# A change to a kernel

A Trainium2 kernel in raw Bass. Each change is traced through the code before it is run; then its result is given, and at the end why.

## The inputs

From the reference program:

~~~python
kernel_name = 'mk_conv_seq_d1_conv_nchw256_r2_2ba782'
_drawn_inputs = setup_inputs
def setup_inputs(seed: int=0):
    np.random.seed(seed)
    _w = jnp.asarray
    def _rec_inputs():
        import jax
        import jax.numpy as jnp
        _gk = jax.random.key(seed)
        x = -0.0002928 + 1 * jax.random.normal(jax.random.fold_in(_gk, 1), (4, 128, 32, 32), jnp.float32)
        return x
    x = _rec_inputs()
    def _L0_conv_setup():
        import jax, jax.numpy as jnp
        import numpy as np
        GN_GROUPS = 8
        GN_EPS = 1e-05
        def _group_norm(x, w, b):
            B, C, H, W = x.shape
            g = x.reshape(B, GN_GROUPS, C // GN_GROUPS, H * W)
            mean = g.mean(axis=(2, 3), keepdims=True)
            var = g.var(axis=(2, 3), keepdims=True)
            g = (g - mean) * jax.lax.rsqrt(var + GN_EPS)
            h = g.reshape(B, C, H * W)
            return h * w[None, :, None] + b[None, :, None]
        key = jax.random.key(seed)
        ks = jax.random.split(key, 11)
        B, C, H, W = (4, 128, 32, 32)
        s = 1.0 / np.sqrt(C)
        inp = {'x': jax.random.normal(ks[0], (B, C, H, W), dtype=jnp.float32), 'gn_w': jnp.ones((C,), jnp.float32), 'gn_b': jnp.zeros((C,), jnp.float32), 'qw': jax.random.normal(ks[1], (C, C), jnp.float32) * s, 'qb': jnp.zeros((C,), jnp.float32), 'kw': jax.random.normal(ks[2], (C, C), jnp.float32) * s, 'kb': jnp.zeros((C,), jnp.float32), 'vw': jax.random.normal(ks[3], (C, C), jnp.float32) * s, 'vb': jnp.zeros((C,), jnp.float32), 'pw': jax.random.normal(ks[4], (C, C), jnp.float32) * s, 'pb': jnp.zeros((C,), jnp.float32)}
        return inp
    _L0_conv_all = _L0_conv_setup()
    _L0_conv_in = {k: v for k, v in _L0_conv_all.items() if k in ('gn_w', 'gn_b', 'qw', 'qb', 'kw', 'kb', 'vw', 'vb', 'pw', 'pb')}
    del _L0_conv_all
    return {'x': x, 'L0_conv_gn_w': _L0_conv_in['gn_w'], 'L0_conv_gn_b': _L0_conv_in['gn_b'], 'L0_conv_qw': _L0_conv_in['qw'], 'L0_conv_qb': _L0_conv_in['qb'], 'L0_conv_kw': _L0_conv_in['kw'], 'L0_conv_kb': _L0_conv_in['kb'], 'L0_conv_vw': _L0_conv_in['vw'], 'L0_conv_vb': _L0_conv_in['vb'], 'L0_conv_pw': _L0_conv_in['pw'], 'L0_conv_pb': _L0_conv_in['pb']}
def setup_inputs(seed=0):
    import zlib
    import numpy as np
    out = dict(_drawn_inputs(seed))
    spreads = {'L0_conv_gn_w': (1.0, 0.2),
     'L0_conv_gn_b': (0.0, 0.1),
     'L0_conv_qb': (0.0, 0.734),
     'L0_conv_kb': (0.0, 0.8),
     'L0_conv_vb': (0.0, 0.1),
     'L0_conv_pb': (0.0, 0.1)}
    factors = {}
    for name, (base, spread) in spreads.items():
        noise = np.random.default_rng([zlib.crc32(name.encode()), seed]).standard_normal(out[name].shape)
        drawn = base * np.exp(spread * noise) if base else spread * noise
        out[name] = jnp.asarray(drawn.astype(out[name].dtype))
    for name, factor in factors.items():
        out[name] = (out[name] * factor).astype(out[name].dtype)
    return out
~~~

## The kernel

This version passes the check below. Parts that the changes do not touch are left out, as marked.

~~~python
from contextlib import ExitStack
import concourse.bass as bass
from concourse import mybir
from concourse.alu_op_type import AluOpType as ALU
F32 = mybir.dt.float32
F32R = mybir.dt.float32r
ACT = mybir.ActivationFunctionType
P = 128
Q = 32
NQ = P // Q
GROUPS = 8
EPS = 1e-5
BANK = 512
GC = 4
VSPLIT = (3, 3, 2)
SETS = (2, 2, 4, 4, 4, 4, 4, 4, 2, 2)
FIRST_UNIT_STEPS = (3, 5, 7, 9)
LAG = 7
def build(nc, x, vectors, weights, out):
    B, C, N = x.shape
    CH = N // P
    KT = N // P
    CQ = GC * Q
    HALVES = N // BANK
    PT = KT // 2
    VP = len(VSPLIT)
    VFIRST = [sum(VSPLIT[:k]) for k in range(VP)]
    SCALE = float(C) ** -0.5
    CPG = C // GROUPS
    STEPS = B * CH
    L = B - 1
    NS = len(SETS)
    LS = NS - 1
    FIRST = [sum(SETS[:k]) for k in range(NS)]
    DIRECT = FIRST[LS]
    SPREAD_BY_DMA = NS - 2
    UW = 2 * CQ
    PN = 2 * P
    PW1 = P + 1
    assert B == 4 and C == P and HALVES == 2 and CH == 8 and KT == CH and sum(VSPLIT) == KT
    with ExitStack() as ctx:
        def sb(name, shape, dt=F32):
            return ctx.enter_context(nc.sbuf_tensor(name, shape, dt))
        def psum(name, shape):
            return ctx.enter_context(nc.psum_tensor(name, shape, F32))
        def sem(name):
            return ctx.enter_context(nc.semaphore(name))
        def set_of(c):
            n = max(k for k in range(NS) if FIRST[k] <= c)
            return n, c - FIRST[n]
        def is_direct(c):
            return c < SETS[0] or c >= DIRECT
        def direct_number(c):
            return c if c < SETS[0] else c - DIRECT + SETS[0]
        def columns(n):
            b, i = FIRST[n] // CH, FIRST[n] % CH
            return b, slice(P * i, P * (i + SETS[n]))
        def divided_in(c):
            for n in range(1, NS):
                last = FIRST[n] - 1
                if c == (FIRST_UNIT_STEPS[last] + (2 if n == 1 else 1) if last < GC else last + LAG + 1):
                    return n - 1
            return None
        w_in = sb("w_in", [P, 4, P])
        QW, KW, PW, VW = range(4)
        cols = sb("cols", [P, 6])
        GNW, GNB, QB, KB, VB, PB = range(6)
        ident = sb("ident", [P, P])
# ... lines 69 to 96 left out
        rden = sb("rden", [P, 2, GC])
        rden_rows = sb("rden_rows", [GC, 2, P])
        rden_bc = sb("rden_bc", [P, 2, BANK])
        xb = sb("xb", [P, B, N])
# ... lines 101 to 104 left out
        row_store = nc.dram_tensor("row_store", [SPREAD_BY_DMA, BANK], F32, kind="Internal").ap()
        S = psum("S", [P, 2, N])
        ACC = psum("ACC", [P, 2, BANK])
        A0 = psum("A0", [P, BANK])
        A1 = psum("A1", [P, BANK])
        sums = [A0[:, 0:PN]] + [ACC[:, n % 2, 0:P * SETS[n]] for n in range(1, LS)] + [S[:, 1, 0:PN]]
        PROD_V, PROD_ROW, PROD_G, PROD_C, PROD_B = 0, P, P + 1, P + 2, P + 3
        product_a = S[:, 0, 0:P]
        x0_loaded = [sem(f"x0_loaded{f}") for f in range(HALVES)]
# ... lines 114 to 118 left out
        cvar_ready, gvar_psum, gvar_ready, rstd_ready = map(sem, ("cvar_ready", "gvar_psum", "gvar_ready", "rstd_ready"))
# ... lines 120 to 123 left out
        g_psum, g_hi_ready, g_lo_ready = map(sem, ("g_psum", "g_hi_ready", "g_lo_ready"))
        v_psum, v_ready, row_ready = map(sem, ("v_psum", "v_ready", "row_ready"))
        xb_ready = sem("xb_ready")
        scores_psum, rowmin_ready, probs_ready, blocks_ready = map(sem, ("scores_psum", "rowmin_ready", "probs_ready", "blocks_ready"))
        moved = [[sem(f"moved{k}_{a}") for a in range(NQ)] for k in range(2)]
        MOVED = 16 * NQ
        part_done = sem("part_done")
        rden_ready, rows_psum, rows_ready, rows_stored = map(sem, ("rden_ready", "rows_psum", "rows_ready", "rows_stored"))
        rows_spread = [sem(f"rows_spread{k}") for k in range(2)]
        bc_psum, bc_ready = map(sem, ("bc_psum", "bc_ready"))
        normed_ready, out_ready, tail_out_ready, stored = map(sem, ("normed_ready", "out_ready", "tail_out_ready", "stored"))
        tp_psum = sem("tp_psum")
        pair_ready = [sem(f"pair_ready{f}") for f in range(HALVES)]
        def moved_view(n):
            return pT[:, n % 2, 0:SETS[n] * N].rearrange("p (a t n) -> p a t n", a=NQ, t=KT)
        def blocks_view(n):
            return blocks[:, n % 2, 0:SETS[n] * N].rearrange("p (j t c q) -> p j t c q", j=NQ, t=KT, c=SETS[n])
        block = ctx.enter_context(nc.Block())
        @block.sync
        def _(sp):
            def move_set(n):
                sp.wait_ge(blocks_ready, FIRST[n + 1] - SETS[0])
                if n > 2:
                    sp.wait_ge(part_done, FIRST[n - 1])
                for a in range(NQ):
                    for j in range(NQ):
                        sp.dma_start(moved_view(n)[Q * j:Q * (j + 1), a].rearrange("p t n -> p (t n)"),
                                     blocks_view(n)[Q * a:Q * (a + 1), j].rearrange("p t c q -> p (t c q)"))\
                          .then_inc(moved[n % 2][a], 16)
            def spread_rows(n):
                sp.wait_ge(rows_ready, n + 1)
                sp.dma_start(row_store[n, 0:P * SETS[n]].rearrange("(c q) -> c q", q=P), rden_rows[0:SETS[n], n % 2, :])\
                  .then_inc(rows_stored, 16)
                sp.wait_ge(rows_stored, 16 * (n + 1))
                if n > 1:
                    sp.wait_ge(out_ready, n - 1)
                sp.dma_start(rden_bc[:, n % 2, 0:P * SETS[n]], row_store[n:n + 1, 0:P * SETS[n]].to_broadcast([P, P * SETS[n]]))\
                  .then_inc(rows_spread[n % 2], 16)
            def store_set(n):
                if n < SPREAD_BY_DMA:
                    sp.wait_ge(out_ready, n + 1)
                else:
                    sp.wait_ge(tail_out_ready, n - SPREAD_BY_DMA + 1)
                b, cs = columns(n)
                sp.dma_start(out[b, :, cs], xb[:, b, cs]).then_inc(stored, 16)
            for f in range(HALVES):
                cs = slice(BANK * f, BANK * (f + 1))
                sp.dma_start(x_sb[:, 0, cs], x[0, :, cs]).then_inc(x0_loaded[f], 16)
            sp.wait_ge(x0_loaded[0], 16)
            sp.dma_start(x_sb[:, 1, :], x[1]).then_inc(x1_loaded, 16)
            sp.dma_start(x_sb[:, 2:B, :], x[2:B].rearrange("b c n -> c b n")).then_inc(xs_loaded, 16)
            spread_rows(0)
            move_set(1)
            spread_rows(1)
            store_set(0)
            for n in range(2, LS - 1):
                move_set(n)
                if n > 2:
                    store_set(n - 2)
                spread_rows(n)
            move_set(LS - 1)
            for n in range(LS - 3, NS):
                store_set(n)
            sp.wait_ge(stored, 16 * NS)
        @block.tensor
        def _(pe):
            def group_deviations(b):
                pe.wait_ge(chan_ready, b + 1)
                if b > 0:
                    pe.wait_ge(gvar_ready, b)
                if b == 2:
                    pe.wait_ge(normed_ready, 1)
                pe.matmul(A0[:, 0:1], deviation[:, :], chan[:, 0:1], start=True, stop=True).then_inc(dmean_psum, 1)
            def group_vars(b):
                pe.wait_ge(cvar_ready, b + 1)
                pe.wait_ge(neg_mean_ready, b + 1)
                pe.matmul(A0[:, 2:3], group_mean[:, :], cvar[:, :], start=True, stop=True).then_inc(gvar_psum, 1)
            def query_key_product():
                pe.wait_ge(w_loaded, 16)
                pe.matmul(product_a, w_in[:, QW, :], w_in[:, KW, :], start=True, stop=True).then_inc(prod_psum, 1)
            def value_products():
# ... lines 205 to 212 left out
                pe.matmul(A1[:, PROD_B:PROD_B + 1], w_in[:, PW, :], cols[:, VB:VB + 1], start=True, stop=True)
                pe.matmul(A1[:, PROD_V:PROD_V + P], w_in[:, VW, :], w_in[:, PW, :], start=True, stop=True).then_inc(prod_psum, 1)
            def keep_warm(n):
                for _ in range(n):
                    pe.matmul(S[:, 0, BANK:BANK + P], ident[:, :], ident[:, :], start=True, stop=True)
            def project_g(b, f):
                to = ACC[:, 0, :] if b == 0 and f == 0 else A1[:, :]
                cs = slice(BANK * f, BANK * (f + 1))
                if b == 0 and f == 0:
                    pe.wait_ge(wa_hi_ready, 1)
                    pe.wait_ge(wa_lo_ready, 1)
                else:
                    pe.wait_ge(v_ready, VP * b if f == 0 else VP * b + 2)
                    pe.wait_ge(row_ready, VP * b if f == 0 else VP * b + 2)
                    if f == 0:
                        pe.wait_ge(rows_ready, 2 * b)
                pe.wait_ge(h_hi_ready, HALVES * b + f + 1)
                pe.matmul(to, wa_hi[:, :], h_hi[:, b % 2, cs], start=True, stop=False)
                pe.matmul(to, wa_lo[:, :], h_hi[:, b % 2, cs], start=False, stop=False)
                if b == 0:
                    pe.wait_ge(h0_lo_ready, f + 1)
                else:
                    pe.wait_ge(h_lo_ready, b)
                pe.matmul(to, wa_hi[:, :], h_lo[:, b % 2, cs], start=False, stop=True).then_inc(g_psum, 1)
            def value_tiles(b, k):
                if b == 0 and k == 0:
                    pe.wait_ge(wpv_ready, 2)
                    pe.wait_ge(bias_ready, 1)
                    pe.wait_ge(h0_ready[0], 1)
                elif k == 0 or k == 2:
                    if b > 0:
                        pe.wait_ge(h_ready, b)
                    pe.wait_ge(g_lo_ready, HALVES * b + 1 + k // 2)
                else:
                    if b == 0 and k == 1:
                        pe.wait_ge(h0_ready[1], 1)
                    pe.wait_ge(v_ready, VP * b + k)
                    pe.wait_ge(row_ready, VP * b + k)
                for u in range(VSPLIT[k]):
                    t = VFIRST[k] + u
                    last = pe.matmul(A1[:, PW1 * u:PW1 * (u + 1)], h[:, P * t:P * (t + 1)], wpv[:, 0:PW1], start=True, stop=True)
                last.then_inc(v_psum, 1)
            def scores(c):
# ... lines 256 to 262 left out
                elif i == 0 or c == 1 or i == GC:
                    half = 2 if i == GC else 1
                    pe.wait_ge(g_hi_ready, HALVES * b + half)
                    pe.wait_ge(g_lo_ready, HALVES * b + half)
                if c > 1:
                    pe.wait_ge(rowmin_ready, c - 1)
# ... lines 269 to 273 left out
                for f in range(HALVES):
                    ks = slice(BANK * f, BANK * (f + 1))
                    last = pe.matmul(S[:, c % 2, ks], g_lo[:, qs], h_hi[:, b % 2, ks], start=False, stop=True)
                last.then_inc(scores_psum, 1)
            def turn_rden(n):
                b = FIRST[n + 1] // CH if n > 1 else 0
                pe.wait_ge(rden_ready, n + 1)
                pe.wait_ge(v_ready, VP * (b + 1))
                pe.wait_ge(row_ready, VP * (b + 1))
                if n > 0:
                    pe.wait_ge(rows_ready, n)
                pe.transpose(A1[0:SETS[n], 0:P], rden[:, n % 2, 0:SETS[n]], ident[:, :]).then_inc(rows_psum, 1)
            def broadcast_rden(n):
                pe.wait_ge(rden_ready, n + 1)
                pe.wait_ge(rowmin_ready, STEPS - 1)
                for c in range(SETS[n]):
                    last = pe.transpose(S[:, 0, BANK * (n % 2) + P * c:BANK * (n % 2) + P * (c + 1)],
                                        rden[:, n % 2, c:c + 1].to_broadcast([P, P]), ident[:, :])
                last.then_inc(bc_psum, 1)
            def direct_unit(n, half):
                if half == 0:
                    for f in range(HALVES):
                        pe.wait_ge(pair_ready[f], 2 if n == 0 else 4)
                    pe.wait_ge(v_ready, VP if n == 0 else VP * B)
                    if n == 0:
                        pe.wait_ge(gvar_ready, 2)
                for t in range(PT * half, PT * (half + 1)):
                    last = pe.matmul(sums[n], v[:, FIRST[n] // CH % 3, t, :], pair_T[:, t].rearrange("p d q -> p (d q)"),
                                     start=(t == 0), stop=(t == KT - 1))
                last.then_inc(part_done, 1)
            def moved_unit(n, u):
                b, size = FIRST[n] // CH, SETS[n]
                a0, width, half = (2 * (u // 2), 2, u % 2) if size == GC else (0, NQ, u)
                if u == 0:
                    pe.wait_ge(v_ready, VP * (b + 1))
                    if n > 2:
                        pe.wait_ge(normed_ready, n - 1)
                    else:
                        for f in range(HALVES):
                            pe.wait_ge(pair_ready[f], 2)
                if half == 0:
                    for a in range(a0, a0 + width):
                        pe.wait_ge(moved[n % 2][a], MOVED * ((n + 1) // 2))
                to = sums[n].rearrange("p (a n) -> p a n", a=NQ)[:, a0:a0 + width]
                for t in range(PT * half, PT * (half + 1)):
                    last = pe.matmul(to, v[:, b % 3, t, :], moved_view(n)[:, a0:a0 + width, t, :], start=(t == 0), stop=(t == KT - 1))
                last.then_inc(part_done, 1)
            def value_unit(m):
                n, u = set_of(m)
                if n in (0, LS):
                    direct_unit(n, u)
                else:
                    moved_unit(n, u)
            def transpose_probs(c):
                k = direct_number(c)
                pe.wait_ge(probs_ready, c + 1)
                for f in range(HALVES):
                    to = (ACC[:, f, :] if c < SETS[0] else (A1, A0)[f])
                    if c == 0:
                        pe.wait_ge(g_lo_ready, HALVES)
                    if c == DIRECT:
                        pe.wait_ge(rows_ready, SPREAD_BY_DMA)
                        pe.wait_ge(gvar_ready, B)
                        pe.wait_ge(part_done, SETS[0])
                    if k > 0:
                        pe.wait_ge(pair_ready[f], k)
                    for w in range(PT):
                        t = PT * f + w
                        last = pe.transpose(to[:, P * w:P * (w + 1)], s_sb[:, c % 3, P * t:P * (t + 1)], ident[:, :])
                    last.then_inc(tp_psum, 1)
            pe.wait_ge(ident_ready, 2)
            keep_warm(9)
# ... lines 346 to 355 left out
            for c in range(STEPS):
# ... lines 357 to 365 left out
                        group_vars(b + 1)
                if i == 2:
                    value_tiles(b, 2)
                if i == 3 and (b == 0 or c > CH):
                    turn_rden(2 * b if b > 0 else 0)
                if i == 5:
                    turn_rden(2 * b + 1)
                if i == 6 and b < L:
                    project_g(b + 1, 0)
                if i == 7 and b < L:
                    value_tiles(b + 1, 0)
                if c > 0 and is_direct(c - 1):
                    transpose_probs(c - 1)
                if c in FIRST_UNIT_STEPS:
                    value_unit(FIRST_UNIT_STEPS.index(c))
                if c >= LAG + GC:
                    value_unit(c - LAG)
            value_unit(STEPS - LAG)
            transpose_probs(STEPS - 1)
            for m in range(STEPS - LAG + 1, FIRST[LS - 1]):
                value_unit(m)
            broadcast_rden(LS - 1)
            broadcast_rden(LS)
            for m in range(FIRST[LS - 1], STEPS):
                value_unit(m)
        @block.scalar
        def _(act):
            def normalize_hi(b, f0, f1):
                act.wait_ge(gshift_ready, b + 1)
                if b > 1:
                    act.wait_ge(scores_psum, CH * (b - 1))
                cs = slice(BANK * f0, BANK * f1)
                act.activation(h_hi[:, b % 2, cs], x_sb[:, b, cs], ACT.Identity, bias=gshift[:, :], scale=gscale[:, :])\
                   .then_inc(h_hi_ready, f1 - f0)
            def normalize(b):
                act.wait_ge(v_psum, VP * b)
                act.activation(h[:, :], x_sb[:, b, :], ACT.Identity, bias=gshift[:, :], scale=gscale[:, :]).then_inc(h_ready, 1)
            def round_g(b, f):
                act.wait_ge(g_psum, HALVES * b + f + 1)
                if b > 0:
                    act.wait_ge(scores_psum, CH * (b - 1) + GC * (f + 1))
                if b == 0 and f == 0:
                    act.wait_ge(g0_lo_first, 1)
                    act.activation(g_hi[:, P:BANK], ACC[:, 0, P:BANK], ACT.Identity, bias=g_bias).then_inc(g_hi_ready, 1)
                    return
                act.activation(g_hi[:, BANK * f:BANK * (f + 1)], A1[:, :], ACT.Identity, bias=g_bias).then_inc(g_hi_ready, 1)
            def round_first_g():
                act.wait_ge(g_psum, 1)
                act.wait_ge(wpv_ready, 1)
                act.activation(g_hi[:, 0:P], ACC[:, 0, 0:P], ACT.Identity, bias=g_bias).then_inc(g0_hi_first, 1)
            def copy_v(b, k):
                act.wait_ge(v_psum, VP * b + k + 1)
                if b > 2:
                    act.wait_ge(part_done, CH * (b - 2))
                n = VSPLIT[k]
                act.copy(v[:, b % 3, VFIRST[k]:VFIRST[k] + n, :],
                         A1[:, 0:PW1 * n].rearrange("p (t c) -> p t c", t=n)[:, :, 0:P]).then_inc(v_ready, 1)
            def exponentials(c):
                n, k = set_of(c)
                act.wait_ge(rowmin_ready, c + 1)
                if n > 1 and k == 0:
                    act.wait_ge(rden_ready, n - 1)
                act.activation(s_sb[:, c % 3, :], s_sb[:, c % 3, :], ACT.Exp, bias=rowmin[:, c % CH:c % CH + 1], scale=-1.0,
                               accum_out=den[:, n % 2, k:k + 1]).then_inc(probs_ready, 1)
            def copy_rows(n):
                act.wait_ge(rows_psum, n + 1)
                if n > 1:
                    act.wait_ge(rows_stored, 16 * (n - 1))
                act.copy(rden_rows[0:SETS[n], n % 2, :], A1[0:SETS[n], 0:P]).then_inc(rows_ready, 1)
            def copy_rden(n):
                act.wait_ge(bc_psum, n - SPREAD_BY_DMA + 1)
                act.wait_ge(out_ready, n - 1)
                act.copy(rden_bc[:, n % 2, 0:PN], S[:, 0, BANK * (n % 2):BANK * (n % 2) + PN]).then_inc(bc_ready, 1)
            def copy_pair(c):
                k = direct_number(c)
                act.wait_ge(tp_psum, HALVES * k + 1)
                if c == DIRECT:
                    act.wait_ge(part_done, SETS[0])
                frm = ACC[:, 0, :] if c < SETS[0] else A1[:, :]
                act.copy(pair_T[:, 0:PT, c % 2, :], frm.rearrange("p (t q) -> p t q", t=PT)).then_inc(pair_ready[0], 1)
            act.dma_start(cols[:, :], vectors).then_inc(cols_loaded, 16)
            act.dma_start(w_in[:, 0:2, :], weights[0:2].rearrange("n a b -> a n b")).then_inc(w_loaded, 16)
# ... lines 448 to 454 left out
            act.wait_ge(prod_psum, 2)
            act.mul(wpv[:, P:P + 3], A1[:, PROD_ROW:PROD_ROW + 3], -SCALE).then_inc(wpv_ready, 1)
            act.copy(wpv[:, 0:P], A1[:, PROD_V:PROD_V + P]).then_inc(wpv_ready, 1)
            act.activation(out_bias[:, :], A1[:, PROD_B:PROD_B + 1], ACT.Identity, bias=cols[:, PB:PB + 1]).then_inc(bias_ready, 1)
            round_first_g()
            round_g(0, 0)
            copy_v(0, 0)
            for c in range(STEPS):
# ... lines 463 to 470 left out
                    normalize_hi(b + 1, 0, HALVES)
                if i == 4 and b < L:
                    normalize(b + 1)
                if i == 4:
                    copy_rows(2 * b if b > 0 else 0)
                if i == 6:
                    copy_rows(2 * b + 1)
                if i == 6 and b < L:
                    round_g(b + 1, 0)
                if i == 7 and b < L:
                    copy_v(b + 1, 0)
                if c > 0 and is_direct(c - 1):
                    copy_pair(c - 1)
                exponentials(c)
            copy_pair(STEPS - 1)
# ... lines 486 to 488 left out
        def _(dve):
            def half_stats(b, f):
                if b == 0:
                    dve.wait_ge(x0_loaded[f], 16)
                else:
                    dve.wait_ge(x1_loaded if b == 1 else xs_loaded, 16)
                    dve.wait_ge(chan_ready, b)
                dve.bn_stats(bn[:, f, :], x_sb[:, b, BANK * f:BANK * (f + 1)]).then_inc(bn_ready, 1)
            def channel_stats(b):
                dve.wait_ge(bn_ready, HALVES * (b + 1))
                if b > 0:
                    dve.wait_ge(dmean_psum, b)
                    dve.wait_ge(cvar_ready, b)
                    dve.wait_ge(neg_mean_ready, b)
                dve.bn_aggr(chan[:, :], bn[:, :, :].rearrange("p a b -> p (a b)")).then_inc(chan_ready, 1)
            def channel_vars(b):
                dve.wait_ge(dmean_psum, b + 1)
                if b > 0:
                    dve.wait_ge(gvar_psum, b)
                    dve.wait_ge(gshift_ready, b)
                dve.scalar_tensor_tensor(cvar[:, :], A0[:, 0:1], A0[:, 0:1], chan[:, 1:2], ALU.mult, ALU.add).then_inc(cvar_ready, 1)
                dve.tensor_tensor(neg_mean[:, :], A0[:, 0:1], chan[:, 0:1], ALU.subtract).then_inc(neg_mean_ready, 1)
            def group_var(b):
                dve.wait_ge(gvar_psum, b + 1)
                if b > 0:
                    dve.wait_ge(rstd_ready, b)
                dve.tensor_scalar(gvar[:, :], A0[:, 2:3], EPS, None, ALU.add).then_inc(gvar_ready, 1)
# ... lines 516 to 526 left out
            def split_h0(f):
                dve.wait_ge(h0_ready[f], 1)
                dve.wait_ge(h_hi_ready, f + 1)
                cs = slice(BANK * f, BANK * (f + 1))
                dve.tensor_tensor(h_lo[:, 0, cs], h[:, cs], h_hi[:, 0, cs].bitcast(F32), ALU.subtract).then_inc(h0_lo_ready, 1)
            def split_g(b, f):
                dve.wait_ge(g_hi_ready, HALVES * b + f + 1)
                cs = slice(BANK * f, BANK * (f + 1))
                if b == 0 and f == 0:
                    dve.scalar_tensor_tensor(g_lo[:, P:BANK], ACC[:, 0, P:BANK], g_bias, g_hi[:, P:BANK].bitcast(F32), ALU.add, ALU.subtract)\
                       .then_inc(g_lo_ready, 1)
                    return
                dve.scalar_tensor_tensor(g_lo[:, cs], A1[:, :], g_bias, g_hi[:, cs].bitcast(F32), ALU.add, ALU.subtract)\
                   .then_inc(g_lo_ready, 1)
            def split_first_g():
                dve.wait_ge(g0_hi_first, 1)
                dve.scalar_tensor_tensor(g_lo[:, 0:P], ACC[:, 0, 0:P], g_bias, g_hi[:, 0:P].bitcast(F32), ALU.add, ALU.subtract)\
                   .then_inc(g0_lo_first, 1)
            def row_terms(b, k):
                n, t0 = VSPLIT[k], VFIRST[k]
                tiles = A1[:, 0:PW1 * n].rearrange("p (t c) -> p t c", t=n)
                dve.wait_ge(v_ready, VP * b + k + 1)
                if b > 1:
                    dve.wait_ge(rowmin_ready, CH * (b - 1))
                dve.tensor_scalar(row_term[:, b % 2, t0:t0 + n], tiles[:, :, P], row_const, None, ALU.add).then_inc(row_ready, 1)
            def drain_scores(c):
                b, i = c // CH, c % CH
                dve.wait_ge(scores_psum, c + 1)
                if i in VFIRST:
                    dve.wait_ge(row_ready, VP * b + VFIRST.index(i) + 1)
                if c > 2:
                    if is_direct(c - 3):
                        dve.wait_ge(tp_psum, HALVES * (direct_number(c - 3) + 1))
                    else:
                        dve.wait_ge(blocks_ready, c - 2 - SETS[0])
                dve.tensor_scalar(s_sb[:, c % 3, :], S[:, c % 2, :], row_term[:, b % 2, i:i + 1], None, ALU.add, ALU.min,
                                  accum_out=rowmin[:, i:i + 1]).then_inc(rowmin_ready, 1)
            def transpose_blocks(c):
                n, k = set_of(c)
                dve.wait_ge(probs_ready, c + 1)
                if n > 2 and k == 0:
                    for a in range(NQ):
                        dve.wait_ge(moved[n % 2][a], MOVED * ((n - 1) // 2))
                dve.transpose(blocks_view(n)[:, :, :, k, :].rearrange("p j t q -> p t j q"),
                              s_sb[:, c % 3, :].rearrange("p (t j q) -> p t j q", t=KT, j=NQ)).then_inc(blocks_ready, 1)
            def invert_denominators(n):
                dve.wait_ge(probs_ready, FIRST[n] + SETS[n])
                if n > 1:
                    dve.wait_ge(rows_psum, n - 1)
                dve.reciprocal(rden[:, n % 2, 0:SETS[n]], den[:, n % 2, 0:SETS[n]]).then_inc(rden_ready, 1)
            def divide(n):
                dve.wait_ge(part_done, FIRST[n] + SETS[n])
                if n < SPREAD_BY_DMA:
                    dve.wait_ge(rows_spread[n % 2], 16 * (n // 2 + 1))
                else:
                    dve.wait_ge(bc_ready, n - SPREAD_BY_DMA + 1)
                by_rden = rden_bc[:, n % 2, 0:P * SETS[n]]
                if n in (0, LS):
                    dve.tensor_tensor(by_rden, sums[n], by_rden, ALU.mult).then_inc(normed_ready, 1)
                else:
                    by_rden = by_rden.rearrange("p (c a q) -> p a c q", c=SETS[n], a=NQ)
                    dve.tensor_tensor(by_rden, sums[n].rearrange("p (a c q) -> p a c q", a=NQ, c=SETS[n]), by_rden, ALU.mult)\
                       .then_inc(normed_ready, 1)
            def add_residual(n):
                b, cs = columns(n)
                dve.wait_ge(normed_ready, n + 1)
                dve.wait_ge(xb_ready, b + 1)
                dve.tensor_tensor(xb[:, b, cs], rden_bc[:, n % 2, 0:P * SETS[n]], xb[:, b, cs], ALU.add).then_inc(tail_out_ready, 1)
            def copy_pair(c):
                k = direct_number(c)
                dve.wait_ge(tp_psum, HALVES * (k + 1))
                if c == DIRECT:
                    dve.wait_ge(part_done, SETS[0])
                frm = ACC[:, 1, :] if c < SETS[0] else A0[:, :]
                dve.tensor_copy(pair_T[:, PT:KT, c % 2, :], frm.rearrange("p (t q) -> p t q", t=PT)).then_inc(pair_ready[1], 1)
            dve.memset(minus_half[:, :], -0.5).then_inc(half_ready, 1)
            half_stats(0, 0)
# ... lines 604 to 624 left out
            for c in range(STEPS):
# ... lines 626 to 632 left out
                if divided_in(c) is not None:
                    divide(divided_in(c))
                drain_scores(c)
                if c > 0 and not is_direct(c - 1):
                    transpose_blocks(c - 1)
                if c in FIRST[1:]:
                    invert_denominators(FIRST.index(c) - 1)
# ... lines 640 to 650 left out
                    half_stats(b + 2, 0)
                    half_stats(b + 2, 1)
                    channel_stats(b + 2)
                if c > 0 and is_direct(c - 1):
                    copy_pair(c - 1)
            invert_denominators(LS)
            copy_pair(STEPS - 1)
            for n in range(SPREAD_BY_DMA - 1, NS):
                divide(n)
                if n >= SPREAD_BY_DMA:
                    add_residual(n)
        @block.gpsimd
        def _(pool):
            def group_scale(b):
                pool.wait_ge(gvar_ready, b + 1)
                if b == 1:
                    pool.wait_ge(h0_ready[0], 1)
                    pool.wait_ge(h_hi_ready, HALVES)
                if b > 1:
                    pool.wait_ge(h_ready, b - 1)
                    pool.wait_ge(h_hi_ready, HALVES * b)
                pool.tensor_tensor(rstd[:, :], gvar[:, :], minus_half[:, :], ALU.pow).then_inc(rstd_ready, 1)
                pool.wait_ge(rstd_ready, b + 1)
                pool.tensor_tensor(gscale[:, :], rstd[:, :], cols[:, GNW:GNW + 1], ALU.mult).then_inc(gscale_ready, 1)
            def split_h(b):
                pool.wait_ge(h_ready, b)
                pool.wait_ge(h_hi_ready, HALVES * (b + 1))
                if b > 1:
                    pool.wait_ge(scores_psum, CH * (b - 1))
                pool.tensor_tensor(h_lo[:, b % 2, :], h[:, :], h_hi[:, b % 2, :].bitcast(F32), ALU.subtract).then_inc(h_lo_ready, 1)
            def add_bias(b):
                if b == 0:
                    pool.wait_ge(bias_ready, 1)
                else:
                    pool.wait_ge(x1_loaded if b == 1 else xs_loaded, 16)
                pool.tensor_scalar(xb[:, b, :], x_sb[:, b, :], 1.0, out_bias[:, :], ALU.mult, ALU.add).then_inc(xb_ready, 1)
            def add_residual(n):
                b, cs = columns(n)
                pool.wait_ge(normed_ready, n + 1)
                pool.wait_ge(xb_ready, b + 1)
                pool.tensor_tensor(xb[:, b, cs], rden_bc[:, n % 2, 0:P * SETS[n]], xb[:, b, cs], ALU.add).then_inc(out_ready, 1)
            pool.memset(ident[:, :], 0.0).then_inc(ident_ready, 1)
            pool.wait_ge(ident_ready, 1)
            pool.affine_select(out=ident[:, :], in_=ident[:, :], compare_op=ALU.not_equal, fill=1.0, base=0,
# ... lines 695 to 704 left out
            pool.wait_ge(gm_ready, 3)
            pool.tensor_tensor(deviation[:, :], ident[:, :], group_mean[:, :], ALU.subtract).then_inc(dev_ready, 1)
            pool.wait_ge(half_ready, 1)
            pool.wait_ge(cols_loaded, 16)
# ... lines 709 to 723 left out
def kernel(x, L0_conv_gn_w, L0_conv_gn_b, L0_conv_qw, L0_conv_qb, L0_conv_kw, L0_conv_kb,
# ... lines 725 to 728 left out
    B, C, H, W = x.shape
# ... lines 730 to 736 left out
    ins = {n: nc.dram_tensor(n, a.shape, mybir.dt.from_np(a.dtype), kind="ExternalInput").ap()
           for n, a in arrays.items()}
    out = nc.dram_tensor("out", arrays["x"].shape, F32, kind="ExternalOutput").ap()
# ... lines 740 to 743 left out
~~~

## The check

Each version is built for the chip and then run in the instruction-level simulator with its race detector on. The run must end, and the outputs must be finite and agree with the reference within bounds. A version can fail by a data race, a semaphore race, a deadlock, NaN or inf, wrong values, a read of memory that it has not written, or a refusal by the build. The simulator fills memory that was never written with NaN and refuses most reads of bytes that still belong to an earlier tile. The race detector takes semaphore waits and drains, with what follows from them, as order. Queue order serves between TensorE's matmuls and transposes, except in the row-tile case below; on another engine it does not order a compute instruction's write after an earlier compute instruction's read, whatever the distance. It also counts as data races, when nothing orders them, two engines on one PSUM bank and 32-partition quadrant, reads included; two matmuls from different row tiles of one tiling mode into one bank and quadrant; and two Pool instructions in which different Q7 cores both read or both write the same 16 partitions, the cores being counted from each operand's start partition. A wait on an engine's compute instruction covers its earlier compute instructions. Most reads of SBUF or PSUM bytes last written under another tensor's name are refused, padding included.

## Change 1, to the kernel above

~~~diff
--- before.py
+++ after.py
@@ -13,9 +13,9 @@
 BANK = 512
 GC = 4
 VSPLIT = (3, 3, 2)
-SETS = (2, 2, 4, 4, 4, 4, 4, 4, 2, 2)
-FIRST_UNIT_STEPS = (3, 5, 7, 9)
-LAG = 7
+SETS = (2, 4, 4, 4, 4, 4, 4, 4, 2)
+FIRST_UNIT_STEPS = (4, 5)
+LAG = 8
 def build(nc, x, vectors, weights, out):
     B, C, N = x.shape
     CH = N // P
@@ -53,13 +53,16 @@
         def direct_number(c):
             return c if c < SETS[0] else c - DIRECT + SETS[0]
         def columns(n):
-            b, i = FIRST[n] // CH, FIRST[n] % CH
-            return b, slice(P * i, P * (i + SETS[n]))
+            return slice(P * FIRST[n], P * (FIRST[n] + SETS[n]))
+        def last_batch(n):
+            return (FIRST[n] + SETS[n] - 1) // CH
+        def crosses(n):
+            return FIRST[n] // CH != last_batch(n)
         def divided_in(c):
-            for n in range(1, NS):
-                last = FIRST[n] - 1
-                if c == (FIRST_UNIT_STEPS[last] + (2 if n == 1 else 1) if last < GC else last + LAG + 1):
-                    return n - 1
+            for n in range(LS - 2):
+                last = FIRST[n] + SETS[n] - 1
+                if c == (FIRST_UNIT_STEPS[last] + 3 if n == 0 else last + LAG + 1):
+                    return n
             return None
         w_in = sb("w_in", [P, 4, P])
         QW, KW, PW, VW = range(4)
@@ -107,7 +110,8 @@
         ACC = psum("ACC", [P, 2, BANK])
         A0 = psum("A0", [P, BANK])
         A1 = psum("A1", [P, BANK])
-        sums = [A0[:, 0:PN]] + [ACC[:, n % 2, 0:P * SETS[n]] for n in range(1, LS)] + [S[:, 1, 0:PN]]
+        sums = [ACC[:, n % 2, 0:P * SETS[n]] for n in range(LS)] + [S[:, 1, 0:PN]]
+        last_sums = [ACC[:, (LS - 1) % 2, 0:UW], ACC[:, LS % 2, 0:UW]]
         PROD_V, PROD_ROW, PROD_G, PROD_C, PROD_B = 0, P, P + 1, P + 2, P + 3
         product_a = S[:, 0, 0:P]
         x0_loaded = [sem(f"x0_loaded{f}") for f in range(HALVES)]
@@ -128,12 +132,14 @@
         moved = [[sem(f"moved{k}_{a}") for a in range(NQ)] for k in range(2)]
         MOVED = 16 * NQ
         part_done = sem("part_done")
-        rden_ready, rows_psum, rows_ready, rows_stored = map(sem, ("rden_ready", "rows_psum", "rows_ready", "rows_stored"))
+        rden_ready, rows_psum, rows_ready = map(sem, ("rden_ready", "rows_psum", "rows_ready"))
+        rows_stored = [sem(f"rows_stored{k}") for k in range(2)]
         rows_spread = [sem(f"rows_spread{k}") for k in range(2)]
         bc_psum, bc_ready = map(sem, ("bc_psum", "bc_ready"))
-        normed_ready, out_ready, tail_out_ready, stored = map(sem, ("normed_ready", "out_ready", "tail_out_ready", "stored"))
+        normed_ready, last_normed, out_ready, tail_out_ready, stored = map(sem, ("normed_ready", "last_normed", "out_ready", "tail_out_ready", "stored"))
         tp_psum = sem("tp_psum")
         pair_ready = [sem(f"pair_ready{f}") for f in range(HALVES)]
+        xb_flat = xb[:, :, :].rearrange("p b n -> p (b n)")
         def moved_view(n):
             return pT[:, n % 2, 0:SETS[n] * N].rearrange("p (a t n) -> p a t n", a=NQ, t=KT)
         def blocks_view(n):
@@ -151,10 +157,7 @@
                                      blocks_view(n)[Q * a:Q * (a + 1), j].rearrange("p t c q -> p (t c q)"))\
                           .then_inc(moved[n % 2][a], 16)
             def spread_rows(n):
-                sp.wait_ge(rows_ready, n + 1)
-                sp.dma_start(row_store[n, 0:P * SETS[n]].rearrange("(c q) -> c q", q=P), rden_rows[0:SETS[n], n % 2, :])\
-                  .then_inc(rows_stored, 16)
-                sp.wait_ge(rows_stored, 16 * (n + 1))
+                sp.wait_ge(rows_stored[n % 2], 16 * (n // 2 + 1))
                 if n > 1:
                     sp.wait_ge(out_ready, n - 1)
                 sp.dma_start(rden_bc[:, n % 2, 0:P * SETS[n]], row_store[n:n + 1, 0:P * SETS[n]].to_broadcast([P, P * SETS[n]]))\
@@ -163,9 +166,13 @@
                 if n < SPREAD_BY_DMA:
                     sp.wait_ge(out_ready, n + 1)
                 else:
-                    sp.wait_ge(tail_out_ready, n - SPREAD_BY_DMA + 1)
-                b, cs = columns(n)
-                sp.dma_start(out[b, :, cs], xb[:, b, cs]).then_inc(stored, 16)
+                    sp.wait_ge(tail_out_ready, 2 if n == LS else 3)
+                at = P * FIRST[n]
+                while at < P * (FIRST[n] + SETS[n]):
+                    b, first = at // N, at % N
+                    width = min(N, first + P * (FIRST[n] + SETS[n]) - at) - first
+                    sp.dma_start(out[b, :, first:first + width], xb[:, b, first:first + width]).then_inc(stored, 16)
+                    at += width
             for f in range(HALVES):
                 cs = slice(BANK * f, BANK * (f + 1))
                 sp.dma_start(x_sb[:, 0, cs], x[0, :, cs]).then_inc(x0_loaded[f], 16)
@@ -176,23 +183,24 @@
             move_set(1)
             spread_rows(1)
             store_set(0)
-            for n in range(2, LS - 1):
+            for n in range(2, LS):
                 move_set(n)
+                if n < SPREAD_BY_DMA:
+                    spread_rows(n)
                 if n > 2:
                     store_set(n - 2)
-                spread_rows(n)
-            move_set(LS - 1)
-            for n in range(LS - 3, NS):
-                store_set(n)
-            sp.wait_ge(stored, 16 * NS)
+            store_set(LS - 2)
+            store_set(LS)
+            store_set(LS - 1)
+            sp.wait_ge(stored, 16 * (NS + sum(crosses(n) for n in range(NS))))
         @block.tensor
         def _(pe):
             def group_deviations(b):
                 pe.wait_ge(chan_ready, b + 1)
                 if b > 0:
                     pe.wait_ge(gvar_ready, b)
-                if b == 2:
-                    pe.wait_ge(normed_ready, 1)
+                if b > 1:
+                    pe.wait_ge(rows_ready, 2 * (b - 1))
                 pe.matmul(A0[:, 0:1], deviation[:, :], chan[:, 0:1], start=True, stop=True).then_inc(dmean_psum, 1)
             def group_vars(b):
                 pe.wait_ge(cvar_ready, b + 1)
@@ -224,8 +232,6 @@
                 else:
                     pe.wait_ge(v_ready, VP * b if f == 0 else VP * b + 2)
                     pe.wait_ge(row_ready, VP * b if f == 0 else VP * b + 2)
-                    if f == 0:
-                        pe.wait_ge(rows_ready, 2 * b)
                 pe.wait_ge(h_hi_ready, HALVES * b + f + 1)
                 pe.matmul(to, wa_hi[:, :], h_hi[:, b % 2, cs], start=True, stop=False)
                 pe.matmul(to, wa_lo[:, :], h_hi[:, b % 2, cs], start=False, stop=False)
@@ -276,13 +282,11 @@
                     last = pe.matmul(S[:, c % 2, ks], g_lo[:, qs], h_hi[:, b % 2, ks], start=False, stop=True)
                 last.then_inc(scores_psum, 1)
             def turn_rden(n):
-                b = FIRST[n + 1] // CH if n > 1 else 0
                 pe.wait_ge(rden_ready, n + 1)
-                pe.wait_ge(v_ready, VP * (b + 1))
-                pe.wait_ge(row_ready, VP * (b + 1))
+                pe.wait_ge(gvar_ready, min(FIRST[n + 1] // CH + 2, B))
                 if n > 0:
                     pe.wait_ge(rows_ready, n)
-                pe.transpose(A1[0:SETS[n], 0:P], rden[:, n % 2, 0:SETS[n]], ident[:, :]).then_inc(rows_psum, 1)
+                pe.transpose(A0[0:SETS[n], 0:P], rden[:, n % 2, 0:SETS[n]], ident[:, :]).then_inc(rows_psum, 1)
             def broadcast_rden(n):
                 pe.wait_ge(rden_ready, n + 1)
                 pe.wait_ge(rowmin_ready, STEPS - 1)
@@ -295,28 +299,33 @@
                     for f in range(HALVES):
                         pe.wait_ge(pair_ready[f], 2 if n == 0 else 4)
                     pe.wait_ge(v_ready, VP if n == 0 else VP * B)
-                    if n == 0:
-                        pe.wait_ge(gvar_ready, 2)
                 for t in range(PT * half, PT * (half + 1)):
                     last = pe.matmul(sums[n], v[:, FIRST[n] // CH % 3, t, :], pair_T[:, t].rearrange("p d q -> p (d q)"),
                                      start=(t == 0), stop=(t == KT - 1))
                 last.then_inc(part_done, 1)
             def moved_unit(n, u):
-                b, size = FIRST[n] // CH, SETS[n]
-                a0, width, half = (2 * (u // 2), 2, u % 2) if size == GC else (0, NQ, u)
-                if u == 0:
+                b, part, half = (FIRST[n] + u) // CH, u // 2, u % 2
+                if half == 0:
                     pe.wait_ge(v_ready, VP * (b + 1))
-                    if n > 2:
+                    if u == 0 and n > 1:
                         pe.wait_ge(normed_ready, n - 1)
-                    else:
-                        for f in range(HALVES):
-                            pe.wait_ge(pair_ready[f], 2)
-                if half == 0:
-                    for a in range(a0, a0 + width):
+                    if u == 2 and n == LS - 1:
+                        pe.wait_ge(normed_ready, n)
+                    for a in range(NQ) if crosses(n) else (2 * part, 2 * part + 1):
                         pe.wait_ge(moved[n % 2][a], MOVED * ((n + 1) // 2))
-                to = sums[n].rearrange("p (a n) -> p a n", a=NQ)[:, a0:a0 + width]
+                probs = moved_view(n)
+                if crosses(n):
+                    cs = slice(2 * Q * part, 2 * Q * (part + 1))
+                    to = sums[n].rearrange("p (a n) -> p a n", a=NQ)[:, :, cs]
+                    probs = probs[:, :, :, cs]
+                elif n == LS - 1:
+                    to = last_sums[part].rearrange("p (a n) -> p a n", a=2)
+                    probs = probs[:, 2 * part:2 * (part + 1)]
+                else:
+                    to = sums[n][:, UW * part:UW * (part + 1)].rearrange("p (a n) -> p a n", a=2)
+                    probs = probs[:, 2 * part:2 * (part + 1)]
                 for t in range(PT * half, PT * (half + 1)):
-                    last = pe.matmul(to, v[:, b % 3, t, :], moved_view(n)[:, a0:a0 + width, t, :], start=(t == 0), stop=(t == KT - 1))
+                    last = pe.matmul(to, v[:, b % 3, t, :], probs[:, :, t, :], start=(t == 0), stop=(t == KT - 1))
                 last.then_inc(part_done, 1)
             def value_unit(m):
                 n, u = set_of(m)
@@ -329,12 +338,14 @@
                 pe.wait_ge(probs_ready, c + 1)
                 for f in range(HALVES):
                     to = (ACC[:, f, :] if c < SETS[0] else (A1, A0)[f])
-                    if c == 0:
-                        pe.wait_ge(g_lo_ready, HALVES)
-                    if c == DIRECT:
+                    if c == 0 and f == 0:
+                        pe.wait_ge(g_lo_ready, 1)
+                    if c == DIRECT and f == 0:
+                        pe.wait_ge(v_ready, VP * B)
+                        pe.wait_ge(row_ready, VP * B)
+                    if c == DIRECT and f == 1:
                         pe.wait_ge(rows_ready, SPREAD_BY_DMA)
                         pe.wait_ge(gvar_ready, B)
-                        pe.wait_ge(part_done, SETS[0])
                     if k > 0:
                         pe.wait_ge(pair_ready[f], k)
                     for w in range(PT):
@@ -366,19 +377,19 @@
                         group_vars(b + 1)
                 if i == 2:
                     value_tiles(b, 2)
-                if i == 3 and (b == 0 or c > CH):
-                    turn_rden(2 * b if b > 0 else 0)
-                if i == 5:
-                    turn_rden(2 * b + 1)
+                if c - 1 in FIRST[1:LS - 1]:
+                    turn_rden(FIRST.index(c - 1) - 1)
                 if i == 6 and b < L:
                     project_g(b + 1, 0)
                 if i == 7 and b < L:
                     value_tiles(b + 1, 0)
-                if c > 0 and is_direct(c - 1):
+                if c - 2 in range(SETS[0]):
+                    transpose_probs(c - 2)
+                if c > DIRECT:
                     transpose_probs(c - 1)
                 if c in FIRST_UNIT_STEPS:
                     value_unit(FIRST_UNIT_STEPS.index(c))
-                if c >= LAG + GC:
+                if c >= LAG + SETS[0]:
                     value_unit(c - LAG)
             value_unit(STEPS - LAG)
             transpose_probs(STEPS - 1)
@@ -386,8 +397,12 @@
                 value_unit(m)
             broadcast_rden(LS - 1)
             broadcast_rden(LS)
-            for m in range(FIRST[LS - 1], STEPS):
-                value_unit(m)
+            value_unit(FIRST[LS - 1])
+            value_unit(FIRST[LS - 1] + 1)
+            value_unit(DIRECT)
+            value_unit(DIRECT + 1)
+            value_unit(FIRST[LS - 1] + 2)
+            value_unit(FIRST[LS - 1] + 3)
         @block.scalar
         def _(act):
             def normalize_hi(b, f0, f1):
@@ -430,12 +445,15 @@
             def copy_rows(n):
                 act.wait_ge(rows_psum, n + 1)
                 if n > 1:
-                    act.wait_ge(rows_stored, 16 * (n - 1))
-                act.copy(rden_rows[0:SETS[n], n % 2, :], A1[0:SETS[n], 0:P]).then_inc(rows_ready, 1)
+                    act.wait_ge(rows_stored[n % 2], 16 * (n // 2))
+                act.copy(rden_rows[0:SETS[n], n % 2, :], A0[0:SETS[n], 0:P]).then_inc(rows_ready, 1)
+                act.wait_ge(rows_ready, n + 1)
+                act.dma_start(row_store[n, 0:P * SETS[n]].rearrange("(c q) -> c q", q=P), rden_rows[0:SETS[n], n % 2, :])\
+                   .then_inc(rows_stored[n % 2], 16)
             def copy_rden(n):
                 act.wait_ge(bc_psum, n - SPREAD_BY_DMA + 1)
                 act.wait_ge(out_ready, n - 1)
-                act.copy(rden_bc[:, n % 2, 0:PN], S[:, 0, BANK * (n % 2):BANK * (n % 2) + PN]).then_inc(bc_ready, 1)
+                act.copy(rden_bc[:, n % 2, 0:P * SETS[n]], S[:, 0, BANK * (n % 2):BANK * (n % 2) + P * SETS[n]]).then_inc(bc_ready, 1)
             def copy_pair(c):
                 k = direct_number(c)
                 act.wait_ge(tp_psum, HALVES * k + 1)
@@ -471,15 +489,17 @@
                     normalize_hi(b + 1, 0, HALVES)
                 if i == 4 and b < L:
                     normalize(b + 1)
-                if i == 4:
-                    copy_rows(2 * b if b > 0 else 0)
-                if i == 6:
-                    copy_rows(2 * b + 1)
+                if i == 4 and c - 2 in FIRST[1:LS - 1]:
+                    copy_rows(FIRST.index(c - 2) - 1)
                 if i == 6 and b < L:
                     round_g(b + 1, 0)
                 if i == 7 and b < L:
                     copy_v(b + 1, 0)
-                if c > 0 and is_direct(c - 1):
+                if i == 7 and c - 1 in FIRST[1:LS - 1]:
+                    copy_rows(FIRST.index(c - 1) - 1)
+                if c - 2 in range(SETS[0]):
+                    copy_pair(c - 2)
+                if c > DIRECT:
                     copy_pair(c - 1)
                 exponentials(c)
             copy_pair(STEPS - 1)
@@ -575,7 +595,7 @@
                     dve.wait_ge(rows_psum, n - 1)
                 dve.reciprocal(rden[:, n % 2, 0:SETS[n]], den[:, n % 2, 0:SETS[n]]).then_inc(rden_ready, 1)
             def divide(n):
-                dve.wait_ge(part_done, FIRST[n] + SETS[n])
+                dve.wait_ge(part_done, FIRST[n] + SETS[n] if n < LS else STEPS - 2)
                 if n < SPREAD_BY_DMA:
                     dve.wait_ge(rows_spread[n % 2], 16 * (n // 2 + 1))
                 else:
@@ -588,10 +608,20 @@
                     dve.tensor_tensor(by_rden, sums[n].rearrange("p (a c q) -> p a c q", a=NQ, c=SETS[n]), by_rden, ALU.mult)\
                        .then_inc(normed_ready, 1)
             def add_residual(n):
-                b, cs = columns(n)
-                dve.wait_ge(normed_ready, n + 1)
-                dve.wait_ge(xb_ready, b + 1)
-                dve.tensor_tensor(xb[:, b, cs], rden_bc[:, n % 2, 0:P * SETS[n]], xb[:, b, cs], ALU.add).then_inc(tail_out_ready, 1)
+                dve.wait_ge(normed_ready, LS)
+                xs = xb_flat[:, columns(n)]
+                dve.tensor_tensor(xs, rden_bc[:, n % 2, 0:P * SETS[n]], xs, ALU.add).then_inc(tail_out_ready, 1)
+            def finish_last_moved(part):
+                n = LS - 1
+                dve.wait_ge(part_done, FIRST[n] + 2 if part == 0 else STEPS)
+                dve.wait_ge(bc_ready, 1)
+                by_rden = rden_bc[:, n % 2, 0:P * GC].rearrange("p (c a q) -> p a c q", c=GC, a=NQ)[:, 2 * part:2 * (part + 1)]
+                dve.tensor_tensor(by_rden, last_sums[part].rearrange("p (a c q) -> p a c q", a=2, c=GC), by_rden, ALU.mult)\
+                   .then_inc(last_normed, 1)
+                dve.wait_ge(last_normed, part + 1)
+                dve.wait_ge(xb_ready, B)
+                xs = xb_flat[:, columns(n)].rearrange("p (c a q) -> p a c q", c=GC, a=NQ)[:, 2 * part:2 * (part + 1)]
+                dve.tensor_tensor(xs, by_rden, xs, ALU.add).then_inc(tail_out_ready, 1)
             def copy_pair(c):
                 k = direct_number(c)
                 dve.wait_ge(tp_psum, HALVES * (k + 1))
@@ -633,6 +663,8 @@
                 if divided_in(c) is not None:
                     divide(divided_in(c))
                 drain_scores(c)
+                if c - 2 in range(SETS[0]):
+                    copy_pair(c - 2)
                 if c > 0 and not is_direct(c - 1):
                     transpose_blocks(c - 1)
                 if c in FIRST[1:]:
@@ -651,14 +683,15 @@
                     half_stats(b + 2, 0)
                     half_stats(b + 2, 1)
                     channel_stats(b + 2)
-                if c > 0 and is_direct(c - 1):
+                if c > DIRECT:
                     copy_pair(c - 1)
             invert_denominators(LS)
             copy_pair(STEPS - 1)
-            for n in range(SPREAD_BY_DMA - 1, NS):
-                divide(n)
-                if n >= SPREAD_BY_DMA:
-                    add_residual(n)
+            divide(LS - 2)
+            finish_last_moved(0)
+            divide(LS)
+            add_residual(LS)
+            finish_last_moved(1)
         @block.gpsimd
         def _(pool):
             def group_scale(b):
@@ -685,10 +718,10 @@
                     pool.wait_ge(x1_loaded if b == 1 else xs_loaded, 16)
                 pool.tensor_scalar(xb[:, b, :], x_sb[:, b, :], 1.0, out_bias[:, :], ALU.mult, ALU.add).then_inc(xb_ready, 1)
             def add_residual(n):
-                b, cs = columns(n)
                 pool.wait_ge(normed_ready, n + 1)
-                pool.wait_ge(xb_ready, b + 1)
-                pool.tensor_tensor(xb[:, b, cs], rden_bc[:, n % 2, 0:P * SETS[n]], xb[:, b, cs], ALU.add).then_inc(out_ready, 1)
+                pool.wait_ge(xb_ready, last_batch(n) + 1)
+                xs = xb_flat[:, columns(n)]
+                pool.tensor_tensor(xs, rden_bc[:, n % 2, 0:P * SETS[n]], xs, ALU.add).then_inc(out_ready, 1)
             pool.memset(ident[:, :], 0.0).then_inc(ident_ready, 1)
             pool.wait_ge(ident_ready, 1)
             pool.affine_select(out=ident[:, :], in_=ident[:, :], compare_op=ALU.not_equal, fill=1.0, base=0,
~~~

### Trace

1. The hunks in order.
- Constants: `SETS` becomes nine sets, `FIRST_UNIT_STEPS = (4, 5)`, `LAG = 8`.
- `columns`, `last_batch`, `crosses`, `divided_in`: flat columns in xb, and new divide steps.
- `sums`, `last_sums`: set 0 moves from A0 to ACC bank 0, and set 7 uses both ACC banks.
- Semaphores: `rows_stored` is split by parity, and `last_normed` and the `xb_flat` view are new.
- SP: `spread_rows` loses its first DMA, `store_set` splits at batch borders, and the tail order is new.
- PE: `group_deviations`, `project_g`, `turn_rden` (A1 to A0), `direct_unit`, `moved_unit`, `transpose_probs`, loop placement and tail order.
- ACT: `copy_rows` reads A0 and issues the row store; `copy_rden` width; `copy_pair` timing.
- DVE: `divide`, `add_residual`, `finish_last_moved`, `copy_pair` timing and tail.
- Pool: `add_residual` uses flat columns and waits for the last batch.

2. Derived numbers: NS=9, LS=8, FIRST=[0,2,6,10,14,18,22,26,30], DIRECT=30, SPREAD_BY_DMA=7. Sets 2, 4 and 6 cross a batch. Units 0 and 1 run at c=4 and 5, units 2..23 at c=10..31, then 24, 25, 26, 27, 30, 31, 28, 29. All 32 occur once. The part_done values at the tail are 28 after unit 27, 30 after unit 31 and 32 after unit 29, matching `FIRST[n] + 2`, `STEPS - 2` and `STEPS`.

3. Does a crossing set use the right v? Set 2 holds steps 6..9. `(FIRST[n] + u) // CH` gives 0,0,1,1, and the slice `2*Q*part` takes c=0,1 then c=2,3, so steps 6,7 use v[0] and 8,9 use v[1]. Output [P,4,64] and moving [P,4,64] agree. The start of part 1 clears bits over the bank, but the Trainium skill (PSUM page) says the data stays, and part 0's accumulation has ended. `copy_v(3,k)` overwrites v[0] after part_done 8, which is units 0..7.

4. ACC reuse. Set 0 writes ACC 0 after `pair_ready[f] >= 2` for both f. Set 1 writes ACC 1, and its removed pair waits are covered by those earlier PE waits. Set n>1 waits normed_ready n-1, hence set n-2 divided. For set 7, part 0 needs normed 6 (set 5, ACC 1) and part 1 needs normed 7 (set 6, ACC 0), from `divide(LS - 2)` ahead of the rest of the DVE tail. PE writes ACC 0 while DVE reads ACC 1 or S[:,1]: different banks.

5. A0 sharing. `turn_rden` runs at c=3,7,11,15,19,23,27 for n=0..6 and waits gvar_ready 2,2,3,3,4,4,4, so the earlier DVE reads of A0 are done. ACT copies at c=4,7,12,15,20,23,28, in order n=0..6. `group_deviations(2)` waits rows_ready 2 and (3) waits rows_ready 4, so they do not overwrite rows still being read. `transpose_probs(30)` with f=1 waits rows_ready 7 and gvar 4; with f=0 it waits v_ready and row_ready 12 for A1. The loss of rows_ready in `project_g` is harmless since A1 no longer holds rows.

6. Does the later `copy_pair` close a cycle? DVE at c=2 waits tp_psum 2 from PE c=2, behind `value_tiles(0, 2)`, which needs g_lo_ready 2. In the earlier placement `transpose_probs(0)` at c=1 needed g_lo_ready 2 before DVE's copy_pair(0) at c=1, so that split comes early enough. At c=3, DVE waits tp_psum 4, behind PE's `turn_rden(0)`, needing rden_ready 1 (DVE c=2) and gvar_ready 2. The step of `group_var(1)` on DVE is left out; PE's `group_vars(b + 1)` stands ahead of `if i == 2`, which suggests c<3 but does not prove it.

7. s_sb reuse: drain 3 waits tp_psum 2 (PE c=2) and drain 4 waits tp_psum 4 (PE c=3). Drain 5 waits blocks_ready 1 (DVE c=3). No cycle in these.

8. Row path. ACT copies, waits its own rows_ready n+1, then issues the DMA on rows_stored[n%2]. `copy_rows(2)` waits rows_stored[0]>=16, so only one DMA per semaphore is in flight. The DMA page of the Trainium skill warns against two in flight on one count, and parity avoids it. SP waits 16,16,32,32,48,48,64 for n=0..6. rden_bc reuse has out_ready n-1. row_store has 7 rows and n ends at 6.

9. SP order. Move 2 needs blocks_ready 8 (DVE c=10), move 3 part_done 6 (PE c=13), move 4 part_done 10 (c=17), move 5 part_done 14 (c=21), move 6 part_done 18 (c=25). The divides run at DVE c=8,14,18,22,26,30. Divide 1 needs part_done 6, reached at PE c=13; divide 4 needs part_done 18 and rows_spread[0] 48, whose row comes from ACT c=20. Transposes of set 5 at DVE c=19 need move 3, and those of set 7 at c=27 need move 5. Each producer is earlier.

10. Stores. Set 2 starts at 768: width min(1024, 1280)-768=256, then batch 1 width 256. There are 9+3=12 DMAs, and `stored` waits 16*12. Tail increments are finish(0), add_residual(8), finish(1), so 2 for set 8 and 3 for set 7 hold.

11. Tail. `broadcast_rden(7)` writes S[:,0,512:1024] and (8) writes S[:,0,0:256], separate banks, after rowmin_ready 31, which covers step 30. Set 7's rden is inverted at c=30. `copy_rden(7)` waits out_ready 6 (set 5), (8) waits 7 (set 6). The calls stand in left-out lines. `divide(8)` waits bc_ready 2. normed_ready reaches 8 from sets 0..6 and 8, equal to `LS`. In `finish_last_moved`, [P,2,4,32] operands agree, and last_normed orders the multiply before the add. add_residual(8) lacks an xb_ready wait, but the same engine already waited xb_ready B in finish(0).

12. Pool order. `add_residual(n)` now completes later: DVE steps 8,14,18,22,26,30 against 7,10,15,19,23,27. If a left-out line put it ahead of an `add_bias` or `group_scale` that ACT or DVE needs sooner, a cycle would form. Pool's call order is left out, so no such cycle follows from printed lines. The wait `last_batch(n) + 1` itself covers both rows of xb.

13. Weighing. No printed line yields a race or wrong index. The riskiest new access is `turn_rden` writing A0 between statistics, closed by `gvar_ready` before it and `rows_ready, 2 * (b - 1)` after it. The remaining doubt is a deadlock through the unseen Pool order or the step of `group_var(1)`. A pass is forecast.

Verdict before the run: it passes the check (chance of passing: 71 in 100).

### Result

The version deadlocked.

~~~text
DeadlockException: Deadlock detected!
simulate(): machine quiescent with 6 timeline(s) still parked — deadlock:
  Core 0: PE is stuck at I-832 (EventSemaphore, just before kernel.py:353): rows_ready (Sem156) is 6 and must be >= 7. Everything found on this core that adds to it has run; ACT I-1065 (TensorCopy, kernel.py:449) is the last in program order.
  Core 0: SP is stuck at I-189 (EventSemaphore, just before kernel.py:163): rows_stored0 (Sem157) is 48 and must be >= 64. Everything found on this core that adds to it has run; ACT I-1049 (DMACopy, kernel.py:451) is the last in program order.
  Core 0: DVE is stuck at I-1483 (EventSemaphore, just before kernel.py:631): tp_psum (Sem168) is 5 and must be >= 6. PE I-836 (Matmult, kernel.py:353) would add 1, but comes 4 instructions after I-832, where PE is stuck; 2 more instructions would add to it.
  Core 0: PL is stuck at I-1589 (EventSemaphore, just before kernel.py:724): normed_ready (Sem163) is 6 and must be >= 7. DVE I-1492 (TensorTensor, kernel.py:608) would add 1, but comes 6 instructions after I-1483, where DVE is stuck; 1 more instruction would add to it.
  Core 0: ACT is stuck at I-1101 (TensorCopy, kernel.py:463): tp_psum (Sem168) is 5 and must be >= 7. PE I-836 (Matmult, kernel.py:353) would add 1, but comes 4 instructions after I-832, where PE is stuck; 2 more instructions would add to it.
~~~

## Trying a fix

PE stops at `rows_ready` 6 of 7, the wait in `transpose_probs(DIRECT)` for `SPREAD_BY_DMA` = 7. SP needs `rows_stored0` 64 and has 48. DVE, ACT and Pool wait behind that PE stop. With `LS` = 8, the new tests use `FIRST[1:LS - 1]`, which is 2, 6, 10, 14, 18, 22. It omits 26, the boundary that stands for n=6. So neither `turn_rden(6)` at c=27 nor `copy_rows(6)` at c=28 is ever emitted, and the row store of set 6 is missing too. Step 5 counted seven calls where there are six. A repair must supply both calls, since sets 0 to 6 all go through `row_store`. Lowering a wait would leave `divide(6)` without its row. `FIRST[1:LS]` adds exactly 26. The test for i == 7 has the same bound; changing it adds no call, because c=27 has i=3.

~~~diff
--- before.py
+++ after.py
@@ -378,5 +378,5 @@
                 if i == 2:
                     value_tiles(b, 2)
-                if c - 1 in FIRST[1:LS - 1]:
+                if c - 1 in FIRST[1:LS]:
                     turn_rden(FIRST.index(c - 1) - 1)
                 if i == 6 and b < L:
@@ -490,5 +490,5 @@
                 if i == 4 and b < L:
                     normalize(b + 1)
-                if i == 4 and c - 2 in FIRST[1:LS - 1]:
+                if i == 4 and c - 2 in FIRST[1:LS]:
                     copy_rows(FIRST.index(c - 2) - 1)
                 if i == 6 and b < L:
@@ -496,5 +496,5 @@
                 if i == 7 and b < L:
                     copy_v(b + 1, 0)
-                if i == 7 and c - 1 in FIRST[1:LS - 1]:
+                if i == 7 and c - 1 in FIRST[1:LS]:
                     copy_rows(FIRST.index(c - 1) - 1)
                 if c - 2 in range(SETS[0]):
~~~

The seventh turn finds `rden_ready` 7 from DVE c=26 and `rows_ready` 6 from ACT c=23. The seventh copy then raises `rows_ready` to 7, and its store raises `rows_stored0` to 64. `invert_denominators(LS)` also gets its `rows_psum` 7. A0 is free by then, since `gvar_ready` is 4. The main risk is a race or wrong value in the tail, which the deadlock kept from running; its printed waits and counts agree, so a pass is likelier. Chance of passing: 82 in 100.

The patched version passed the check.

The run confirms that the two missing calls were the fault and that the tail, which the deadlock had kept from running, passes the check; the patched version was not run on a chip. The patch cures the fault and gives up no part of the change. The hunk at `if i == 7` emits no new call and only keeps the bounds alike. No hunk was tested alone.

## Why change 1 failed

A wait for at least a count cannot pass when the whole program holds too few increments, whatever the order of the engines. The rule follows from the code and the message, and the Trainium skill's page on debugging hangs names unsatisfiable semaphore waits as a cause, so a chip would hang too; no chip run was made. Before the change, the tests on `i` gave eight turns and eight row copies, equal to the old `SPREAD_BY_DMA`.

The trace in hindsight. Step 5 is wrong where it lists `turn_rden` at c=27 and an ACT copy at c=28, both for n=6. It expected one call per DMA-spread set and never evaluated the end of `FIRST[1:LS - 1]` in the tests on PE and ACT. Step 2 already held the numbers for that.

Step 5's closing of the A0 reuse at c=31 by "rows_ready 7" rested on the same count. Step 8 listed SP's waits up to 64 without counting the increments. The divides that step 9 looked at are only those of sets whose rows exist. Steps 4 and 11 assumed that `divide(LS - 2)` and the rest of the tail are reached, which holds only in the patched version.

Step 13 forecast a pass without seeing the wrong bound in the printed slices. It placed the deadlock risk in Pool order and `group_var(1)`. Neither produced the stall, and the run got past the `gvar_ready` wait at c=3 that step 6 left open.

To carry over. When a change replaces per-batch calls by a membership test on a slice of set starts, write out the slice with its excluded end. Then compare the sum of the increments that the producer calls make with the largest value that any engine waits for.
